# A change to a kernel

A Trainium2 kernel in Tile. Each change is traced through the code before it is run; then its result is given, and at the end why.

## The inputs

From the reference program:

~~~python
kernel_name = 'mk_adaln_attn_ffn_d1_seqx_r4_ac83b5'
~~~

The reference program's inputs, by name, type and shape:

~~~text
x: float32 [2, 1024, 256]
cond_8: float32 [2, 8]
L0_cond_W_base: float32 [256, 256]
L0_cond_b_base: float32 [256]
L0_cond_As: float32 [8, 16, 256]
L0_cond_Bs: float32 [8, 256, 16]
L0_attn_in_proj_w: float32 [1024, 256]
L0_attn_out_proj_w: float32 [256, 512]
L0_attn_conv_w_f: float32 [512, 4]
L0_attn_conv_b_f: float32 [512]
L0_attn_x_proj_w_f: float32 [48, 512]
L0_attn_dt_proj_w_f: float32 [512, 16]
L0_attn_dt_proj_b_f: float32 [512]
L0_attn_A_log_f: float32 [512, 16]
L0_attn_D_f: float32 [512]
L0_attn_conv_w_r: float32 [512, 4]
L0_attn_conv_b_r: float32 [512]
L0_attn_x_proj_w_r: float32 [48, 512]
L0_attn_dt_proj_w_r: float32 [512, 16]
L0_attn_dt_proj_b_r: float32 [512]
L0_attn_A_log_r: float32 [512, 16]
L0_attn_D_r: float32 [512]
L0_cond2_weight: float32 [8, 256, 256]
L0_cond2_mask: float32 [256, 256]
L0_cond2_bias: float32 [256]
L0_ffn_Wg: float32 [256, 8]
L0_ffn_bg: float32 [8]
L0_ffn_W1: float32 [8, 256, 1024]
L0_ffn_W2: float32 [8, 1024, 256]
L0_ffn_W3: float32 [8, 256, 1024]
~~~

## The kernel

This version passes the check below. Parts that the changes do not touch are left out, as marked.

~~~python
from contextlib import ExitStack
from functools import partial
import concourse.bass as bass
import concourse.tile as tile
from concourse import mybir
from concourse.bass import ds, ts
from concourse.masks import make_identity, make_upper_triangular
from concourse._compat import with_exitstack
F32 = mybir.dt.float32
BF16 = mybir.dt.bfloat16
I32 = mybir.dt.int32
AF = mybir.ActivationFunctionType
ALU = mybir.AluOpType
AX = mybir.AxisListType
PSUM = bass.MemoryType.PSUM
P = 128
B, L, DM = 2, 1024, 256
NT = B * L
DI, NS, DTR, DC = 512, 16, 16, 4
NE, HF = 8, 1024
TC = 512
KD = DM // P
KI = DI // P
KH = HF // P
NCH = L // TC
PADX = DC - 1
QW = 32
NI = P // QW
NG = NS // NI
NQ = DI // QW
LORA_SCALE = 2.0
# ... lines 32 to 35 left out
WBUFS = 3
ROW_B, ROW_C, ROW_DT, XROWS = 0, 32, 64, 80
# ... lines 38 to 61 left out
):
    nc = tc.nc
    const = ctx.enter_context(tc.tile_pool(name="const", bufs=1))
    ident = const.tile([P, P], F32, name="ident")
    make_identity(nc, ident)
    xT = const.tile([P, KD, NT], F32, name="xT")
    xT_src = xT_in.rearrange("(k p) t -> p k t", p=P)
    wbotT = const.tile([P, B, KD, DM], F32, name="wbotT")
    c2_bias_sb = const.tile([P, KD], F32, name="c2_bias_sb")
    moe_dram = ctx.enter_context(tc.tile_pool(name="moe_dram", bufs=1, space=bass.MemoryType.DRAM))
    yrows = moe_dram.tile([NT + P, DM], F32, name="yrows")
    xrows = moe_dram.tile([NT + P, DM], F32, name="xrows")
    xrows0 = moe_dram.tile([L, DM], F32, name="xrows0")
    in_eff = const.tile([P, B, KD, 2 * DI], F32, name="in_eff")
    xp = const.tile([P, KI, L + 2 * PADX], F32, name="xp")
    wg_sb = const.tile([P, KD, NE], F32, name="wg_sb")
    bg_sb = const.tile([P, NE], F32, name="bg_sb")
    logits = const.tile([P, NTT, NE], F32, name="logits")
    consumed = const.tile([P, NE], F32, name="consumed")
    eid = const.tile([P, WBUFS + NBLK], F32, name="eid")
    ctl = const.tile([P, 2, NBLK], I32, name="ctl")
    pair = ctx.enter_context(tc.tile_pool(name="pair", bufs=2))
    small = ctx.enter_context(tc.tile_pool(name="small", bufs=2))
    mamba = ExitStack()
# ... lines 86 to 91 stand in the diff
            dict(
                conv_w=mconst.tile([P, KI, DC], F32, name=f"conv_w_{tag}"),
                conv_b=mconst.tile([P, KI], F32, name=f"conv_b_{tag}"),
                xprojT=mconst.tile([P, KI, XROWS], F32, name=f"xprojT_{tag}"),
                dtprojT=mconst.tile([XROWS, DI], F32, name=f"dtprojT_{tag}"),
                dt_b=mconst.tile([P, KI], F32, name=f"dt_b_{tag}"),
                a=mconst.tile([P, NQ, NG], F32, name=f"a_{tag}"),
                d=mconst.tile([P, KI], F32, name=f"d_{tag}"),
# ... lines 100 to 123 stand in the diff
        for k in range(DC):
# ... lines 125 to 235 stand in the diff
        ident[0:NS, 0:NS]
        .rearrange("n (i s) -> n i s", s=NG)
# ... lines 238 to 268 stand in the diff
                ps, in_eff[:, b, k, ts(m, P)], xT[:, k, cols], start=(k == 0), stop=(k == KD - 1)
            )
    def step(product, act=(), hold=1, vector=(), pool=(), then=()):
        return dict(
            product=product,
            act=list(act),
            hold=hold,
            vector=list(vector),
            pool=list(pool),
            then=list(then),
            ready=lambda: True,
        )
    def step_in(b, c, m):
        box = {}
        def product():
            box["ps"] = bank(f"px_{b}_{c}_{m}")
            project(box["ps"], b, m, ds(b * L + c * TC, TC))
        def evict():
            nc.scalar.activation(
                xp[:, m, ds(PADX + c * TC, TC)],
                box["ps"],
                AF.Identity,
                bias=in_bias[:, m : m + 1],
            )
        return step(product, [evict])
    szs = {}
    def step_gate(i, m):
        b, rev, c = order[i]
        box = {}
        def product():
            if m == 0:
                szs[i] = pair.tile([P, KI, TC], F32, tag="sz", name=f"sz_{i}")
            box["ps"] = bank(f"pz_{i}_{m}")
            project(box["ps"], b, KI + m, ds(b * L + c * TC, TC))
        def evict():
            nc.scalar.activation(
                szs[i][:, m, :], box["ps"], AF.Identity, bias=in_bias[:, KI + m : KI + m + 1]
# ... lines 306 to 312 stand in the diff
        blk = blocks[i] = {}
        blk["xc"] = xc = pair.tile([P, KI, TC], F32, tag="xc", name=f"xc_{nm}")
        out = []
        def conv(d):
            box = {}
            def product():
                box["ps"] = bank(f"pcv_{nm}_{d}")
                for k in range(DC):
                    off = c * TC + (2 * PADX - k if rev else k)
                    nc.tensor.matmul(
                        box["ps"],
                        cdiag[:, d, k, :],
                        xp[:, d, ds(off, TC)],
                        start=(k == 0),
# ... lines 327 to 344 stand in the diff
                box["e"] = small.tile([P, TC], F32, tag=tag, name=f"silu_{tag}_{nm}")
                nc.scalar.activation(box["e"], v, AF.Exp, scale=-1.0)
            def act2():
                nc.scalar.activation(box["e"], box["e"], AF.Ln, bias=1.0)
            def act3():
                nc.scalar.activation(box["e"], box["e"], AF.Exp, scale=-1.0)
            def multiply():
                nc.gpsimd.tensor_tensor(v, v, box["e"], ALU.mult)
                blk["gated"] = blk.get("gated", 0) + counts
            return [act1, act2, act3], multiply
        def also(st, acts, multiply):
            st.setdefault("also", []).append(step(None, acts, pool=[multiply]))
        def x_proj():
# ... lines 358 to 370 stand in the diff
                nc.scalar.copy(blk["xdbl"], box["ps"][0:XROWS, :])
            def write_c():
                blk["crow"] = dram.tile([NI, NG * TC], F32, tag="crow", name=f"crow_{nm}")
                nc.sync.dma_start(
                    blk["crow"].rearrange("i (s t) -> (i s) t", s=NG),
                    blk["xdbl"][ROW_C : ROW_C + NS, :],
                )
            def read_c(s):
                if s == 0:
                    blk["c4"] = pair.tile([P, NG, TC], F32, tag="c4", name=f"c4_{nm}")
                nc.sync.dma_start(
                    blk["c4"][:, s, :],
                    blk["crow"][:, ts(s, TC)].unsqueeze(1).to_broadcast([NI, QW, TC]),
                )
            reads = [partial(read_c, s) for s in range(NG)]
# ... lines 386 to 392 stand in the diff
                nc.tensor.matmul(
                    box["ps"],
                    w["dtprojT"][ROW_DT : ROW_DT + DTR, ts(d, P)],
                    blk["xdbl"][ROW_DT : ROW_DT + DTR, :],
                    start=True,
                    stop=True,
                )
# ... lines 400 to 409 stand in the diff
                nc.scalar.activation(tile_("ev"), box["ps"], AF.Abs, bias=bias)
            def act1():
                nc.scalar.activation(box["ev"], box["ev"], AF.Exp, scale=-1.0)
            def act2():
                nc.scalar.activation(tile_("u"), box["ev"], AF.Identity, bias=1.0)
            def act3():
                nc.scalar.activation(tile_("av"), box["u"], AF.Ln)
# ... lines 417 to 443 stand in the diff
                out[d]["act"] += acts
                out[d]["pool"].append(multiply)
                if rev and d in (1, 2):
                    also(out[d], *silu(szs[i][:, d - 1, :], tags[d - 1]))
            out[-1]["hold"] = len(out[-1]["act"])
        if i + 1 < nblk and order[i + 1][1] != rev:
            out[-1]["pool"] += [partial(conv_diagonals, 1 - rev, d) for d in range(KI)]
        out.append(x_proj())
# ... lines 452 to 458 stand in the diff
        box = {}
        def product():
            assert (i, KI - 1) in taken
            box["ps"] = bank(f"po_{i}_{m}")
            for k in range(KI):
                nc.tensor.matmul(
                    box["ps"],
                    out_projT_sb[:, k, ts(m, P)],
                    ysums[c][:, k, :],
                    start=(k == 0),
                    stop=(k == KI - 1),
                )
        def evict():
            x_m = xT[:, m, ds(b * L + c * TC, TC)]
            nc.vector.tensor_tensor(x_m, x_m, box["ps"], ALU.add)
        return step(product, hold=0, vector=[evict])
    taken = set()
    states, ysums, hbs, spreads, das, quads = {}, {}, {}, {}, {}, {}
    def broadcast_b(i):
        b4 = blocks[i]["b4"] = ps_b.tile([P, NG, TC], F32, tag="b4", name=f"b4_{i}")
        for s in range(NG):
            nc.tensor.matmul(
                b4[:, s, :],
                sel[:, s].rearrange("n i c -> n (i c)"),
                blocks[i]["xdbl"][ROW_B : ROW_B + NS, :],
                start=True,
                stop=True,
            )
    def spread(j):
        i, g = divmod(j, NQ)
        rows = blocks[i]["rows"]
        assert blocks[i].get("written", 0) > g // NI, (i, g)
        out = []
        for w, tag in enumerate(("dt4", "dtx4")):
            t = ring.tile([P, TC], F32, tag=tag, name=f"{tag}_{j}")
            nc.sync.dma_start(
                t, rows[w, ts(g, QW), :].unsqueeze(0).to_broadcast([NI, QW, TC])
            )
            out.append(t)
        spreads[j] = out
    def decay(j, s):
        if j >= total:
            return
        i, g = divmod(j, NQ)
        da = das[j, s] = ps_a.tile([P, TC], F32, tag="da", name=f"da_{j}_{s}")
        a = dirs[order[i][1]]["a"]
        nc.scalar.activation(da, spreads[j][0], AF.Exp, scale=a[:, g, s : s + 1])
    def inject(j):
        i, g = divmod(j, NQ)
        b, rev, c = order[i]
        if i % NCH == 0 and g == 0:
            states[b, rev] = small.tile([P, NQ, NG], F32, tag="state", name=f"state_{i}")
        hb = hbs[j] = hpool.tile([P, NG, TC], F32, tag="hb", name=f"hb_{j}")
# ... lines 512 to 522 left out
    def scan(j, s):
        i, g = divmod(j, NQ)
        b, rev, c = order[i]
        turned = -1 if rev else 1
        h_s = hbs[j][:, s, ::turned]
        nc.vector.tensor_tensor_scan(
            h_s,
            das.pop((j, s))[:, ::turned],
            h_s,
            0.0 if i % NCH == 0 else states[b, rev][:, g, s : s + 1],
            ALU.mult,
            ALU.add,
        )
    def readout(j):
        i, g = divmod(j, NQ)
        b, rev, c = order[i]
        hb = hbs[j]
        if i % NCH != NCH - 1:
            nc.gpsimd.tensor_copy(states[b, rev][:, g, :], hb[:, :, 0 if rev else TC - 1])
        if j + 1 < total:
            nc.gpsimd.tensor_tensor(hb, hb, blocks[i]["c4"], ALU.mult)
            return
        for s in range(NG):
            eng = nc.vector if s == NG - 1 else nc.gpsimd
            eng.tensor_tensor(hb[:, s, :], hb[:, s, :], blocks[i]["c4"][:, s, :], ALU.mult)
    def add_states(group):
        i, g = divmod(group[0], NQ)
        b, rev, c = order[i]
        d = g // NI
        w, xc = dirs[rev], blocks[i]["xc"]
        if g % NI == 0:
            yp = quads[i] = ps_y.tile([P, TC], F32, tag="yp", name=f"yp_{i}_{d}")
            nc.tensor.matmul(
                yp, w["ddiag"][:, d, :], xc[:, d, :], start=True, stop=False, skip_group_check=True
# ... lines 557 to 561 left out
        yp = quads[i]
# ... lines 563 to 576 left out
    def take(i, d):
        b, rev, c = order[i]
        if not rev and d == 0:
            ysums[c] = pair.tile([P, KI, TC], F32, tag="ysum", name=f"ysum_{i}")
        yp, ysum = quads[i], ysums[c]
# ... lines 582 to 587 left out
    def last_out(m, ks):
        if m not in outs:
            if m == 0:
                outs[m] = ps_m.tile([P, TC], F32, tag="mm", name="po_last_0")
            else:
                b_left.append(ps_b.tile([P, NG, TC], F32, tag="b4", name="b_left"))
# ... lines 594 to 604 left out
    NQC = TC // P
# ... lines 606 to 665 left out
        start, evict = banked([P, NQC, NE], logits_product, partial(logits_evict, t=t), f"plog_{t}")
        out.append(step(start, hold=0, vector=[evict]))
# ... lines 668 to 751 left out
        rest = f32(n2)
# ... lines 753 to 780 left out
        box = {}
# ... lines 782 to 847 left out
        own = tiles(f32(n2 * NE), i=2, t=nt, e=NE)
        at, over, off = f32(n2), f32(n2), f32(n2)
# ... lines 850 to 870 left out
        after = tiles(f32(nb * NE), k=nb, e=NE)
        AB = [P, nb, NE]
        cols = ds(WBUFS + j0, nb)
# ... lines 874 to 936 left out
        index = index_of[ph] = const.tile([P, nb], I32, name=f"index_{ph}")
# ... lines 938 to 989 left out
    def load_weights(j):
        if j < WBUFS:
            wbufs.append(
                (
                    pair.tile([P, KD, HF], F32, tag="sz", name=f"w1_{j}"),
                    pair.tile([P, KD, HF], F32, tag="xc", name=f"w3_{j}"),
                    pair.tile([P, KH, DM], F32, tag="c4", name=f"w2_{j}"),
                )
            )
        e = nc.sync.value_load(ctl[0:1, 0, j : j + 1], min_val=0, max_val=NE - 1)
        how = {}
        if j >= WBUFS:
            how["cond"] = nc.sync.value_load(ctl[0:1, 1, j : j + 1], min_val=0, max_val=1)
        w1_sb, w3_sb, w2_sb = wbufs[j % WBUFS]
# ... lines 1004 to 1027 stand in the diff
        first = [step_in(0, 1, m) for m in range(KI)] if i == 0 else []
        out = [step_out(i - 1, m) for m in range(KD)] if i and order[i - 1][1] else []
        between = []
        if i + 1 in new:
            between += [step_in(b + 1, 1, m) for m in range(KI)]
        if i + 2 in new:
            between += [step_in(b + 1, 0, m) for m in range(KI)]
        if i + 2 < nblk and order[i + 2][1]:
# ... lines 1036 to 1038 left out
        *conv, x_proj, d0, d1, d2, d3 = steps_prepare(i + 1)
        assert len(conv) == KI
        deltas = [d0, d1, d2, d3]
        tail = []
        if i + 3 == nblk:
            tail = t01[:2]
        elif i + 2 == nblk:
            between, tail = t01[2:] + t00[:1], t00[1:2]
        rest = [x_proj]
        for st in deltas:
            rest += [st, between.pop(0) if between else None]
        return first + conv[:2] + out + conv[2:] + rest + between + tail
# ... lines 1051 to 1060 stand in the diff
            small.tile([P, TC], F32, tag=tag, name=f"route_{tag}") for tag in ("dt", "ev", "u")
        ]
        free = [0] * len(slots)
        def f32(n):
            k = next(k for k in range(len(slots)) if free[k] + n <= TC)
            free[k] += n
            return slots[k][:, free[k] - n : free[k]]
        half = small.tile([P, 2 * TC], BF16, tag="av", name="route_av")
        used = [0]
        def bf16(n):
            used[0] += n
            assert used[0] <= 2 * TC
            return half[:, used[0] - n : used[0]]
        hoff = [
            small.tile([P, NT0, P], BF16, tag=tag, name=f"hoff_0_{tag}") for tag in ("dt", "ev")
# ... lines 1076 to 1078 left out
        halves = small.tile([P, 2, DM], F32, tag="av", name="zeros")
# ... lines 1080 to 1091 left out
        def f():
            for k in keys:
                for g in r0[k]:
                    g()
# ... lines 1096 to 1105 left out
    beside(last_block, 5, sp=[zero_spare])
    beside(last_block, 0, act=[route_first])
    beside(last_block, 1, vector=run("first"))
    beside(last_block, 2, vector=run("second"))
    beside(last_block, 3, vector=run("picked", "cum"))
    beside(last_block, 4, act=run("exp"))
    beside(last_block, 5, pool=run("denominator"))
    beside(last_block, 6, vector=run("inverse", "counts", "ends"))
    beside(last_block, 7, vector=run("places"), pool=run("gates"))
    beside(last_block, 8, vector=run("blocks"))
    beside(last_block, 9, vector=run("experts"), pool=run("hot_0"))
    beside(last_block, 10, pool=run("hot_1", "values"))
    beside(last_block, 13, pool=run("index") + [lambda: gather(0, r0["xg"][:, 0, :])])
    beside(last_block, 14, pool=[lambda: gather(1, r0["xg"][:, 1, :])])
# ... lines 1120 to 1136 stand in the diff
    def begin(st):
        nonlocal held
        st["product"]()
        held = st["hold"] + len(st["vector"])
        for one in [st, *st.get("also", ())]:
            for k, f in enumerate(one["act"]):
                frees = one is st and k < st["hold"]
                act_q.append((f, frees, one if k == len(one["act"]) - 1 else None))
        vec_q.extend(st["vector"])
    def after_act(j, st):
        if st["pool"]:
            pool_q.extend((f, st if k == len(st["pool"]) - 1 else None) for k, f in enumerate(st["pool"]))
        else:
            after_pool(j, st)
    def after_pool(j, st):
        for k, f in enumerate(st["then"]):
            if f:
                sp_q.setdefault(j + (1 if st["pool"] else 1 + k), []).append(f)
    def next_act(j):
        nonlocal held
        f, frees, st = act_q.pop(0)
        f()
# ... lines 1159 to 1181 stand in the diff
        injects.pop(0)()
        if ("act", j) in takes:
# ... lines 1184 to 1190 stand in the diff
            broadcast_b(i + 1)
        if steps and (not steps[0] or not held and steps[0]["ready"]()):
# ... lines 1193 to 1198 stand in the diff
            if g0 % NI == NI - 2:
                rev0 = order[i0][1]
                takes["vec" if rev0 else "act", j + 1 if rev0 else j + 2] = partial(
                    take, i0, g0 // NI
                )
        if j + KD >= total:
            last_out(j + KD - total, range(KI - 1))
        for s in range(NG):
            scan(j, s)
# ... lines 1208 to 1215 stand in the diff
            elif s == NG - 2:
                for f in more["vector"]:
                    f()
# ... lines 1219 to 1225 stand in the diff
        for f in more["pool"]:
            f()
        readout(j)
        pin(mark)
    assert not (steps or act_q or pool_q or vec_q or sp_q or extra or takes)
    NH = HF // TC
    def hidden(j, n, xs, pa, pb, h):
        w1_sb, w3_sb, _ = wbufs[j % WBUFS]
        for w_sb, ps in ((w1_sb, pa), (w3_sb, pb)):
            for k in range(KD):
                nc.tensor.matmul(
                    ps, xs[:, k, :], w_sb[:, k, ts(n, TC)], start=(k == 0), stop=(k == KD - 1)
# ... lines 1238 to 1240 left out
    mark = len(traced)
# ... lines 1242 to 1245 left out
    pt = b_left[0][:, 0, 0:DM].rearrange("p (k t) -> p k t", k=KD)
# ... lines 1247 to 1261 left out
    moe = ctx.enter_context(tc.tile_pool(name="moe", bufs=1, **own))
    ps_ab = ctx.enter_context(tc.tile_pool(name="ps_ab", bufs=2, space=PSUM, **own))
    ps_t = ctx.enter_context(tc.tile_pool(name="ps_t", bufs=2, space=PSUM, **own))
    ps_o = ctx.enter_context(tc.tile_pool(name="ps_o", bufs=2, space=PSUM, **own))
    def scale(j):
# ... lines 1267 to 1269 left out
    def turn(j):
        xg = coming.pop(j)
        pt = ps_t.tile([P, KD, P], F32, tag="t", name=f"pxs_{j}")
# ... lines 1273 to 1283 left out
    def turn_hidden(j, h):
        hT = work.tile([P, KH, P], F32, tag="hT", name=f"hT_{j}")
        per = TC // P
        for n in range(NH):
            pt = ps_t.tile([P, per, P], F32, tag="t", name=f"phT_{j}_{n}")
            for k in range(per):
                nc.tensor.transpose(pt[:, k, :], h[n][:, ts(k, P)], ident)
            copy = nc.scalar.copy if n % 2 == 0 else nc.vector.tensor_copy
# ... lines 1292 to 1315 left out
        made.append(moe.tile([P, n], dtype, name=f"route_{len(made)}"))
# ... lines 1317 to 1343 left out
    mark = len(traced)
    for j in range(2, GATHERS):
        fetch(j)
    xs, before = r0["xs"], None
# ... lines 1348 to 1382 left out
        before = h
    second_layer(NBLK - 1, turn_hidden(NBLK - 1, before))
    pin(mark)
    yrs = [pair.tile([P, L // P, DM], F32, tag="ysum", name=f"yr_{b}") for b in range(B)]
# ... lines 1387 to 1417 left out
        xp = a[f"L0_attn_x_proj_w_{s}"]
# ... lines 1419 to 1460 left out
~~~

## The check

Each version is built for the chip and then run in the instruction-level simulator with its race detector on. The run must end, and the outputs must be finite and agree with the reference within bounds. A version can fail by a data race, a semaphore race, a deadlock, NaN or inf, wrong values, a read of memory that it has not written, or a refusal by the build. The simulator fills memory that was never written with NaN and refuses most reads of bytes that still belong to an earlier tile. Tile gives a tile its slot at its first write; tiles of one tag take their slots in the order in which the code first writes them, while other ready work may be reordered; a deadlock over slots is found when the kernel is built.

## Change 1, to the kernel above

~~~diff
--- before.py
+++ after.py
@@ -86,6 +86,8 @@
     dram = mamba.enter_context(tc.tile_pool(name="dram", bufs=2, space=bass.MemoryType.DRAM))
     mconst = mamba.enter_context(tc.tile_pool(name="mconst", bufs=1))
     in_bias = mconst.tile([P, 2 * KI], F32, name="in_bias")
+    out_projT_sb = mconst.tile([P, KI, DM], F32, name="out_projT_sb")
+    fold = mconst.tile([P, QW], F32, name="fold")
     dirs = []
     for tag, (conv_w, conv_b, xprojT, dtprojT, dt_b, a_log, d_skip) in (("f", dir_f), ("r", dir_r)):
         dirs.append(
@@ -100,24 +102,27 @@
                 ddiag=mconst.tile([P, KI, P], F32, name=f"ddiag_{tag}"),
             )
         )
-    def load_dir(rev):
+    def load_dir(rev, eng):
         conv_w, conv_b, xprojT, dtprojT, dt_b, a_log, d_skip = (dir_f, dir_r)[rev]
         w = dirs[rev]
-        nc.scalar.dma_start(w["conv_w"], conv_w.rearrange("(k p) c -> p k c", p=P))
-        nc.scalar.dma_start(w["conv_b"], conv_b)
-        nc.scalar.dma_start(w["xprojT"], xprojT.rearrange("(k p) m -> p k m", p=P))
-        nc.scalar.dma_start(w["dtprojT"][ROW_DT : ROW_DT + DTR, :], dtprojT)
-        nc.scalar.dma_start(w["dt_b"], dt_b)
+        eng.dma_start(w["conv_w"], conv_w.rearrange("(k p) c -> p k c", p=P))
+        eng.dma_start(w["conv_b"], conv_b)
+        eng.dma_start(w["xprojT"], xprojT.rearrange("(k p) m -> p k m", p=P))
+        eng.dma_start(w["dtprojT"][ROW_DT : ROW_DT + DTR, :], dtprojT)
+        eng.dma_start(w["dt_b"], dt_b)
         for i in range(NI):
-            nc.scalar.dma_start(
+            eng.dma_start(
                 w["a"][ts(i, QW)], a_log[:, ts(i, NG)].rearrange("(g c) s -> c g s", c=QW)
             )
-        nc.scalar.dma_start(w["d"], d_skip)
-    def ready_dir(rev):
+        eng.dma_start(w["d"], d_skip)
+    def ready_a(rev):
+        a = dirs[rev]["a"]
+        nc.scalar.activation(a, a, AF.Exp)
+    def ready_d(rev, ds_=range(KI)):
         w = dirs[rev]
-        nc.scalar.activation(w["a"], w["a"], AF.Exp)
-        nc.gpsimd.tensor_scalar(w["a"], w["a"], -1.0, None, ALU.mult)
-        for d in range(KI):
+        if 0 in ds_:
+            nc.gpsimd.tensor_scalar(w["a"], w["a"], -1.0, None, ALU.mult)
+        for d in ds_:
             nc.gpsimd.tensor_scalar(w["ddiag"][:, d, :], ident, w["d"][:, d : d + 1], None, ALU.mult)
     cdiag = mconst.tile([P, KI, DC, P], F32, name="cdiag")
     def conv_diagonals(rev, d):
@@ -125,111 +130,73 @@
             nc.gpsimd.tensor_scalar(
                 cdiag[:, d, k, :], ident, dirs[rev]["conv_w"][:, d, k : k + 1], None, ALU.mult
             )
-    with (
-        tc.tile_pool(name="fold_sb", bufs=1) as fsb,
-        tc.tile_pool(name="c2", bufs=1) as c2,
-        tc.tile_pool(name="fold_ps", bufs=2, space=PSUM) as fps,
-    ):
-        w_baseT_sb = fsb.tile([P, KD, DM], F32, name="w_baseT_sb")
-        asT_sb = fsb.tile([P, KD, P], F32, name="asT_sb")
-        bsT_sb = fsb.tile([P, DM], F32, name="bsT_sb")
-        crow_sb = fsb.tile([P, B], F32, name="crow_sb")
-        b_base_sb = fsb.tile([P, KD], F32, name="b_base_sb")
-        in_projT_sb = fsb.tile([P, KD, 2 * DI], F32, name="in_projT_sb")
-        nc.sync.dma_start(asT_sb, asT.rearrange("(k p) m -> p k m", p=P))
-        nc.sync.dma_start(bsT_sb, bsT)
-        nc.sync.dma_start(crow_sb, cond_rows)
-        nc.sync.dma_start(w_baseT_sb, w_baseT.rearrange("(k p) m -> p k m", p=P))
-        nc.sync.dma_start(b_base_sb, b_base)
-        load_dir(0)
-        for n in range(2):
-            nc.sync.dma_start(
-                in_projT_sb[:, :, ts(n, DI)],
-                in_projT[:, ts(n, DI)].rearrange("(k p) m -> p k m", p=P),
-            )
-            nc.sync.dma_start(xT[:, :, ds(n * TC, TC)], xT_src[:, :, ds(n * TC, TC)])
-        for d in range(KI):
-            conv_diagonals(0, d)
-        as_ps = fps.tile([P, DM], F32, tag="w", name="as_ps")
-        for k in range(KD):
-            nc.tensor.transpose(as_ps[:, ts(k, P)], asT_sb[:, k, :], ident)
-        as_sb = fsb.tile([P, DM], F32, name="as_sb")
-        nc.vector.tensor_copy(as_sb, as_ps)
-        bsT_w = fsb.tile([P, B, DM], F32, name="bsT_w")
-        w_eff = fsb.tile([P, B, KD, DM], F32, name="w_eff")
-        def effective(b):
-            nc.vector.tensor_scalar(
-                bsT_w[:, b, :], bsT_sb, crow_sb[:, b : b + 1], LORA_SCALE, ALU.mult, ALU.mult
-            )
-            for m in range(KD):
-                pw = fps.tile([P, DM], F32, tag="w", name=f"pw_{b}_{m}")
-                for k in range(KD):
-                    cols = ts(k, P)
-                    nc.tensor.matmul(
-                        pw[:, cols], bsT_w[:, b, ts(m, P)], as_sb[:, cols], start=True, stop=False
-                    )
-                    nc.tensor.matmul(
-                        pw[:, cols], w_baseT_sb[:, k, ts(m, P)], ident, start=False, stop=True
-                    )
-                nc.vector.tensor_copy(w_eff[:, b, m, :], pw)
-        def effective_in(b, n):
-            for k in range(KD):
-                pe = fps.tile([P, DI], F32, tag="e", name=f"pe_{b}_{k}_{n}")
-                for m in range(KD):
-                    nc.tensor.matmul(
-                        pe,
-                        w_eff[:, b, m, ts(k, P)],
-                        in_projT_sb[:, m, ts(n, DI)],
-                        start=(m == 0),
-                        stop=(m == KD - 1),
-                    )
-                nc.vector.tensor_copy(in_eff[:, b, k, ts(n, DI)], pe)
-        def bias_in(n):
-            pib = fps.tile([P, KI], F32, tag="w", name=f"pib_{n}")
-            for m in range(KI):
-                for k in range(KD):
-                    nc.tensor.matmul(
-                        pib[:, m : m + 1],
-                        in_projT_sb[:, k, ds(n * DI + m * P, P)],
-                        b_base_sb[:, k : k + 1],
-                        start=(k == 0),
-                        stop=(k == KD - 1),
-                    )
-            nc.vector.tensor_copy(in_bias[:, ts(n, KI)], pib)
-        effective(0)
-        effective_in(0, 0)
-        bias_in(0)
-        for b in range(B):
-            if b:
-                effective(b)
-                effective_in(b, 0)
-            effective_in(b, 1)
-        bias_in(1)
-        c2_w_sb = c2.tile([P, NE, KD, DM], F32, name="c2_w_sb")
-        c2_m_sb = c2.tile([P, KD, DM], F32, name="c2_m_sb")
-        y_sb = c2.tile([P, B * NE], F32, name="y_sb")
-        nc.sync.dma_start(y_sb, cond.partition_broadcast(P))
-        nc.sync.dma_start(c2_bias_sb, c2_bias)
-        nc.sync.dma_start(c2_m_sb, c2_maskT.rearrange("(k p) o -> p k o", p=P))
-        for k in range(KD):
-            nc.sync.dma_start(
-                c2_w_sb[:, :, k, :], c2_wT[:, ts(k, P), :].rearrange("g p o -> p g o")
-            )
-        for b in range(B):
-            wb = wbotT[:, b]
-            for g in range(NE):
-                y_bg = y_sb[:, b * NE + g : b * NE + g + 1]
-                if g == 0:
-                    nc.vector.tensor_scalar(wb, c2_w_sb[:, g], y_bg, None, ALU.mult)
-                else:
-                    nc.vector.scalar_tensor_tensor(wb, c2_w_sb[:, g], y_bg, wb, ALU.mult, ALU.add)
-            nc.vector.tensor_tensor(wb, wb, c2_m_sb, ALU.mult)
-    ready_dir(0)
-    load_dir(1)
-    out_projT_sb = mconst.tile([P, KI, DM], F32, name="out_projT_sb")
-    nc.sync.dma_start(out_projT_sb, out_projT.rearrange("(k p) m -> p k m", p=P))
-    for b in range(1, B):
-        nc.sync.dma_start(xT[:, :, ds(b * L, L)], xT_src[:, :, ds(b * L, L)])
+    own = dict(reuse_waits="tile")
+    ps_b = mamba.enter_context(tc.tile_pool(name="ps_b", bufs=1, space=PSUM, **own))
+    ps_a = mamba.enter_context(tc.tile_pool(name="ps_a", bufs=2, space=PSUM, **own))
+    ps_y = mamba.enter_context(tc.tile_pool(name="ps_y", bufs=1, space=PSUM, **own))
+    ps_m = mamba.enter_context(tc.tile_pool(name="ps_m", bufs=1, space=PSUM, **own))
+    banks_of = {"da": ps_a, "yp": ps_y, "mm": ps_m}
+    first_banks = []
+    def bank(name):
+        tag = first_banks.pop(0) if first_banks else "mm"
+        return banks_of[tag].tile([P, TC], F32, tag=tag, name=name)
+    traced = nc.cur_bb.bb.instructions
+    pinned = {}
+    def pin(start):
+        no_sync = mybir.DependencyInfo(
+            mybir.DependencyClass.NoSync, mybir.DependencyReason.DATA
+        )
+        for ins in traced[start:]:
+            if ins.engine in pinned:
+                tc.add_manual_dep(ins, pinned[ins.engine], no_sync, reason="in order")
+            pinned[ins.engine] = ins.name
+    mark = len(traced)
+    early = ExitStack()
+    c2 = early.enter_context(tc.tile_pool(name="c2", bufs=1))
+    fsb = early.enter_context(tc.tile_pool(name="fold_sb", bufs=1))
+    c2_w_sb = c2.tile([P, NE, KD, DM], F32, name="c2_w_sb")
+    c2_m_sb = c2.tile([P, KD, DM], F32, name="c2_m_sb")
+    y_sb = c2.tile([P, B * NE], F32, name="y_sb")
+    w_baseT_sb = fsb.tile([P, KD, DM], F32, name="w_baseT_sb")
+    asT_sb = fsb.tile([P, KD, P], F32, name="asT_sb")
+    bsT_sb = fsb.tile([P, DM], F32, name="bsT_sb")
+    crow_sb = fsb.tile([P, B], F32, name="crow_sb")
+    b_base_sb = fsb.tile([P, KD], F32, name="b_base_sb")
+    as_sb = fsb.tile([P, DM], F32, name="as_sb")
+    bsT_w = fsb.tile([P, B, DM], F32, name="bsT_w")
+    in_projT_sb = pair.tile([P, KD, 2 * DI], F32, tag="sz", name="in_projT_sb")
+    w_eff = pair.tile([P, 2, B, KD, DM], F32, tag="ysum", name="w_eff")[:, 0]
+    def load_half(n):
+        nc.sync.dma_start(
+            in_projT_sb[:, :, ts(n, DI)],
+            in_projT[:, ts(n, DI)].rearrange("(k p) m -> p k m", p=P),
+        )
+    def load_x(t0, n):
+        nc.sync.dma_start(xT[:, :, ds(t0, n)], xT_src[:, :, ds(t0, n)])
+    nc.sync.dma_start(asT_sb, asT.rearrange("(k p) m -> p k m", p=P))
+    nc.sync.dma_start(bsT_sb, bsT)
+    nc.sync.dma_start(crow_sb, cond_rows)
+    nc.sync.dma_start(w_baseT_sb, w_baseT.rearrange("(k p) m -> p k m", p=P))
+    nc.sync.dma_start(b_base_sb, b_base)
+    load_dir(0, nc.scalar)
+    load_half(0)
+    load_x(0, TC)
+    nc.sync.dma_start(y_sb, cond.partition_broadcast(P))
+    nc.sync.dma_start(c2_bias_sb, c2_bias)
+    for g in range(NE):
+        nc.sync.dma_start(c2_w_sb[:, g], c2_wT[g].rearrange("(k p) o -> p k o", p=P))
+    nc.sync.dma_start(c2_m_sb, c2_maskT.rearrange("(k p) o -> p k o", p=P))
+    load_half(1)
+    load_x(TC, TC)
+    nc.gpsimd.memset(xp[:, :, 0:PADX], 0.0)
+    nc.gpsimd.memset(xp[:, :, PADX + L : L + 2 * PADX], 0.0)
+    ON_PE = 1
+    for d in (ON_PE, 0, 2, 3):
+        conv_diagonals(0, d)
+    for b in range(B):
+        nc.vector.tensor_scalar(
+            bsT_w[:, b, :], bsT_sb, crow_sb[:, b : b + 1], LORA_SCALE, ALU.mult, ALU.mult
+        )
     sel = dirs[0]["dtprojT"][0:NS, :].rearrange("n (s i c) -> n s i c", s=NG, i=NI)
     nc.vector.tensor_copy(
         sel.rearrange("n s i c -> n i s c"),
@@ -238,31 +205,72 @@
         .unsqueeze(3)
         .to_broadcast([NS, NI, NG, QW]),
     )
-    fold = mconst.tile([P, QW], F32, name="fold")
     nc.vector.tensor_reduce(fold, ident.rearrange("p (i c) -> p c i", c=QW), AX.X, ALU.add)
-    nc.sync.dma_start(wg_sb, wg.rearrange("(k p) e -> p k e", p=P))
-    nc.sync.dma_start(bg_sb, bg.partition_broadcast(P))
-    own = dict(reuse_waits="tile")
-    hpool = mamba.enter_context(tc.tile_pool(name="hpool", bufs=4, **own))
-    ring = mamba.enter_context(tc.tile_pool(name="ring", bufs=3, **own))
-    ps_b = mamba.enter_context(tc.tile_pool(name="ps_b", bufs=1, space=PSUM, **own))
-    ps_a = mamba.enter_context(tc.tile_pool(name="ps_a", bufs=2, space=PSUM, **own))
-    ps_y = mamba.enter_context(tc.tile_pool(name="ps_y", bufs=1, space=PSUM, **own))
-    ps_m = mamba.enter_context(tc.tile_pool(name="ps_m", bufs=1, space=PSUM, **own))
+    first_banks += ["yp"]
+    as_ps = bank("as_ps")[:, 0:DM]
+    for k in range(KD):
+        nc.tensor.transpose(as_ps[:, ts(k, P)], asT_sb[:, k, :], ident)
+    nc.vector.tensor_copy(as_sb, as_ps)
+    def effective_product(b, m, pw):
+        for k in range(KD):
+            cols = ts(k, P)
+            nc.tensor.matmul(
+                pw[:, cols], bsT_w[:, b, ts(m, P)], as_sb[:, cols], start=True, stop=False
+            )
+            nc.tensor.matmul(
+                pw[:, cols], w_baseT_sb[:, k, ts(m, P)], ident, start=False, stop=True
+            )
+    def in_product(b, k, n, pe):
+        for m in range(KD):
+            nc.tensor.matmul(
+                pe,
+                w_eff[:, b, m, ts(k, P)],
+                in_projT_sb[:, m, ts(n, DI)],
+                start=(m == 0),
+                stop=(m == KD - 1),
+            )
+    def bias_product(n, pib):
+        for m in range(KI):
+            for k in range(KD):
+                nc.tensor.matmul(
+                    pib[:, m : m + 1],
+                    in_projT_sb[:, k, ds(n * DI + m * P, P)],
+                    b_base_sb[:, k : k + 1],
+                    start=(k == 0),
+                    stop=(k == KD - 1),
+                )
+    wbot = [(b, g) for g in range(NE) for b in range(B)] + [(b, NE) for b in range(B)]
+    def make_wbot(n):
+        for b, g in [wbot.pop(0) for _ in range(n)]:
+            wb = wbotT[:, b]
+            if g == NE:
+                nc.vector.tensor_tensor(wb, wb, c2_m_sb, ALU.mult)
+                continue
+            y_bg = y_sb[:, b * NE + g : b * NE + g + 1]
+            if g == 0:
+                nc.vector.tensor_scalar(wb, c2_w_sb[:, g], y_bg, None, ALU.mult)
+            else:
+                nc.vector.scalar_tensor_tensor(wb, c2_w_sb[:, g], y_bg, wb, ALU.mult, ALU.add)
+    first_banks += ["da", "da", "mm", "yp", "da"]
+    for m in range(KD):
+        pw = bank(f"pw_0_{m}")[:, 0:DM]
+        effective_product(0, m, pw)
+        nc.vector.tensor_copy(w_eff[:, 0, m, :], pw)
+    for k in range(KD):
+        pe = bank(f"pe_0_{k}_0")
+        in_product(0, k, 0, pe)
+        (nc.vector.tensor_copy, nc.scalar.copy)[k](in_eff[:, 0, k, 0:DI], pe)
+    pib = bank("pib_0")[:, 0:KI]
+    bias_product(0, pib)
+    nc.vector.tensor_copy(in_bias[:, 0:KI], pib)
+    ready_a(0)
+    ready_d(0)
+    AHEAD = 2
     order = []
     for b in range(B):
         order += [(b, 0, c) for c in range(NCH)] + [(b, 1, c) for c in reversed(range(NCH))]
     nblk = len(order)
     total = nblk * NQ
-    starting = True
-    turn_no = [0]
-    def bank(name):
-        turn_no[0] += 1
-        if starting and turn_no[0] % 3:
-            return ps_a.tile([P, TC], F32, tag="da", name=name)
-        return ps_m.tile([P, TC], F32, tag="mm", name=name)
-    nc.gpsimd.memset(xp[:, :, 0:PADX], 0.0)
-    nc.gpsimd.memset(xp[:, :, PADX + L : L + 2 * PADX], 0.0)
     def project(ps, b, m, cols):
         for k in range(KD):
             nc.tensor.matmul(
@@ -306,7 +314,7 @@
             )
         return step(product, [evict])
     blocks = {}
-    def steps_prepare(i):
+    def steps_prepare(i, spares={}):
         b, rev, c = order[i]
         w = dirs[rev]
         nm = f"{b}_{rev}_{c}"
@@ -327,18 +335,10 @@
                         stop=(k == DC - 1),
                     )
             def evict():
-                done = nc.scalar.activation(
-                    xc[:, d, :],
-                    box["ps"],
-                    AF.Silu if starting else AF.Identity,
-                    bias=w["conv_b"][:, d : d + 1],
+                nc.scalar.activation(
+                    xc[:, d, :], box["ps"], AF.Identity, bias=w["conv_b"][:, d : d + 1]
                 )
-                if starting and d == KI - 1:
-                    exp_and_log_after(done)
             return step(product, [evict])
-        def exp_and_log_after(done):
-            with tc.issue_after(done.ins):
-                nc.scalar.preload_act_table_set("natural_log_exp_and_others")
         def silu(v, tag, counts=0):
             box = {}
             def act1():
@@ -358,13 +358,14 @@
             box = {}
             def product():
                 box["ps"] = bank(f"pd_{nm}")
-                for k in range(KI):
+                ks = FIRST_TURN if i == 0 else range(KI)
+                for k in ks:
                     nc.tensor.matmul(
                         box["ps"][0:XROWS, :],
                         w["xprojT"][:, k, :],
                         xc[:, k, :],
-                        start=(k == 0),
-                        stop=(k == KI - 1),
+                        start=(k == ks[0]),
+                        stop=(k == ks[-1]),
                     )
             def evict():
                 blk["xdbl"] = small.tile([XROWS, TC], F32, tag="xdbl", name=f"xdbl_{nm}")
@@ -386,7 +387,7 @@
             st = step(product, [evict], then=[write_c, None, *reads])
             st["ready"] = lambda: blk.get("gated") == KI
             return st
-        def delta(d):
+        def delta(d, spare=None):
             box = {}
             def product():
                 box["ps"] = bank(f"pt_{nm}_{d}")
@@ -400,10 +401,12 @@
                 if d == 0:
                     blk["rows"] = dram.tile([2, DI, TC], F32, tag="rows", name=f"rows_{nm}")
             def tile_(tag):
+                if spare:
+                    box[tag] = spare[:, ("dt", "u", "ev", "av").index(tag), :]
+                    return box[tag]
                 box[tag] = small.tile([P, TC], F32, tag=tag, name=f"{tag}_{nm}_{d}")
                 return box[tag]
             bias = w["dt_b"][:, d : d + 1]
-            adder = nc.vector if starting and d < 2 else nc.gpsimd
             def evict1():
                 nc.scalar.activation(tile_("dt"), box["ps"], AF.Relu, bias=bias)
             def evict2():
@@ -417,27 +420,30 @@
             def act4():
                 nc.scalar.activation(box["u"], box["u"], AF.Identity, bias=-1.0)
             def add1():
-                adder.tensor_tensor(box["ev"], box["ev"], box["u"], ALU.subtract)
+                nc.gpsimd.tensor_tensor(box["ev"], box["ev"], box["u"], ALU.subtract)
             def add2():
-                adder.tensor_tensor(box["av"], box["av"], box["ev"], ALU.add)
+                nc.gpsimd.tensor_tensor(box["av"], box["av"], box["ev"], ALU.add)
             def add3():
-                adder.tensor_tensor(box["dt"], box["dt"], box["av"], ALU.add)
+                nc.gpsimd.tensor_tensor(box["dt"], box["dt"], box["av"], ALU.add)
             def add4():
-                adder.tensor_tensor(box["u"], box["dt"], xc[:, d, :], ALU.mult)
+                nc.gpsimd.tensor_tensor(box["u"], box["dt"], xc[:, d, :], ALU.mult)
             def write1():
                 nc.sync.dma_start(blk["rows"][0, ts(d, P), :], box["dt"])
             def write2():
                 blk["wrote"] = nc.sync.dma_start(blk["rows"][1, ts(d, P), :], box["u"])
                 blk["written"] = d + 1
-            return step(
-                product,
-                [evict1, evict2, act1, act2, act3, act4],
-                hold=2,
-                pool=[add1, add2, add3, add4],
-                then=[write1, write2],
+            return dict(
+                step(
+                    product,
+                    [evict1, evict2, act1, act2, act3, act4],
+                    hold=2,
+                    pool=[add1, add2, add3, add4],
+                    then=[write1, write2],
+                ),
+                box=box,
             )
         out += [conv(d) for d in range(KI)]
-        if not starting:
+        if i:
             tags = ("ev", "u", "av", "dt")
             for d, tag in enumerate(tags):
                 acts, multiply = silu(xc[:, d, :], tag, 1)
@@ -452,7 +458,7 @@
         if rev:
             for d in (2, 3):
                 also(out[-1], *silu(szs[i][:, d, :], tags[d]))
-        out += [delta(d) for d in range(KI)]
+        out += [delta(d, spares.get(d)) for d in range(KI)]
         return out
     def step_out(i, m):
         b, rev, c = order[i]
@@ -1004,24 +1010,108 @@
         nc.sync.dma_start(w1_sb, w1[ds(e, 1)].rearrange("o (k p) h -> p (o k) h", p=P), **how)
         nc.sync.dma_start(w3_sb, w3[ds(e, 1)].rearrange("o (k p) h -> p (o k) h", p=P), **how)
         nc.sync.dma_start(w2_sb, w2[ds(e, 1)].rearrange("o (k p) m -> p (o k) m", p=P), **how)
-    with tc.high_priority():
-        last = []
-        for st in [step_in(0, 0, m) for m in range(KI)] + steps_prepare(0):
-            st["product"]()
-            for f in st["act"] + st["pool"]:
-                f()
-            if st["pool"]:
-                for f in st["then"]:
-                    f()
+    FIRST_TURN = (2, 3, 0, ON_PE)
+    px_first = ps_b.tile([P, KI, TC], F32, tag="b4", name="px_first")
+    for m in FIRST_TURN:
+        project(px_first[:, m, :], 0, m, ds(0, TC))
+        nc.scalar.activation(
+            xp[:, m, ds(PADX, TC)], px_first[:, m, :], AF.Identity, bias=in_bias[:, m : m + 1]
+        )
+    spares = {
+        d: pair.tile([P, 4, TC], F32, tag=tag, name=f"first_dt_{d}") for d, tag in ((2, "c4"), (3, "sz"))
+    }
+    first_block = steps_prepare(0, spares)
+    blk, w = blocks[0], dirs[0]
+    xc = blk["xc"]
+    make_wbot(4)
+    for d in FIRST_TURN[:-1]:
+        for k in range(DC):
+            taps, tap = xp[:, d, ds(k, TC)], w["conv_w"][:, d, k : k + 1]
+            if k == 0:
+                nc.vector.tensor_scalar(xc[:, d, :], taps, tap, None, ALU.mult)
             else:
-                last += [f for f in st["then"] if f]
-            if blocks[0].get("written") == 2 and last:
-                with tc.issue_after(blocks[0]["wrote"].ins):
-                    for f in last:
-                        f()
-                last = []
-    starting = False
-    ready_dir(1)
+                nc.vector.scalar_tensor_tensor(
+                    xc[:, d, :], taps, tap, xc[:, d, :], ALU.mult, ALU.add
+                )
+        nc.scalar.activation(xc[:, d, :], xc[:, d, :], AF.Silu, bias=w["conv_b"][:, d : d + 1])
+    first_banks += ["da", "mm", "da", "da"]
+    pcv = bank("pcv_first")
+    for k in range(DC):
+        nc.tensor.matmul(
+            pcv, cdiag[:, ON_PE, k, :], xp[:, ON_PE, ds(k, TC)], start=(k == 0), stop=(k == DC - 1)
+        )
+    done = nc.scalar.activation(
+        xc[:, ON_PE, :], pcv, AF.Silu, bias=w["conv_b"][:, ON_PE : ON_PE + 1]
+    )
+    with tc.issue_after(done.ins):
+        nc.scalar.preload_act_table_set("natural_log_exp_and_others")
+    x_proj, d0, d1, d2, d3 = first_block[KI:]
+    x_proj["product"]()
+    for f in x_proj["act"]:
+        f()
+    write_c, _, *read_c = x_proj["then"]
+    write_c()
+    make_wbot(6)
+    d0["product"]()
+    pt = d0["box"]["ps"]
+    t0 = {
+        k: small.tile([P, TC], F32, tag=k, name=f"first_{k}") for k in ("dt", "ev", "u", "av")
+    }
+    bias = w["dt_b"][:, 0:1]
+    nc.scalar.activation(t0["ev"], pt, AF.Abs, bias=bias)
+    nc.scalar.activation(t0["ev"], t0["ev"], AF.Exp, scale=-1.0)
+    nc.scalar.activation(t0["av"], t0["ev"], AF.Ln, bias=1.0)
+    nc.vector.tensor_scalar(t0["dt"], pt, bias, 0.0, ALU.add, ALU.max)
+    nc.vector.tensor_scalar(t0["u"], t0["ev"], 1.0, 1.0, ALU.add, ALU.subtract)
+    nc.vector.tensor_tensor(t0["ev"], t0["ev"], t0["u"], ALU.subtract)
+    nc.vector.tensor_tensor(t0["dt"], t0["dt"], t0["ev"], ALU.add)
+    nc.vector.tensor_tensor(t0["dt"], t0["dt"], t0["av"], ALU.add)
+    nc.vector.tensor_tensor(t0["u"], t0["dt"], xc[:, 0, :], ALU.mult)
+    d0["box"].update(t0)
+    for f in d0["then"]:
+        f()
+    d1["product"]()
+    broadcast_b(0)
+    for f in d1["act"]:
+        f()
+    first_banks += ["da", "da"]
+    for st in (d2, d3):
+        st["product"]()
+        for f in st["act"][: st["hold"]]:
+            f()
+    def effective_1(ps):
+        for m in range(KD):
+            effective_product(1, m, ps[:, ts(m, DM)])
+    rest = [
+        (partial(bias_product, 1), in_bias[:, KI : 2 * KI]),
+        (effective_1, w_eff[:, 1].rearrange("p m c -> p (m c)")),
+    ]
+    rest += [(partial(in_product, 0, k, 1), in_eff[:, 0, k, DI : 2 * DI]) for k in range(KD)]
+    for n in range(2):
+        rest += [
+            (partial(in_product, 1, k, n), in_eff[:, 1, k, ts(n, DI)]) for k in range(KD)
+        ]
+    def rest_product(n):
+        product, out = rest.pop(0)
+        first_banks.append(n)
+        ps = bank(f"rest_{len(rest)}")[:, 0 : out.shape[-1]]
+        product(ps)
+        return lambda: nc.scalar.copy(out, ps)
+    evicts = [rest_product(n) for n in ("mm", "yp")]
+    make_wbot(len(wbot))
+    early.close()
+    hpool = mamba.enter_context(tc.tile_pool(name="hpool", bufs=4, **own))
+    ring = mamba.enter_context(tc.tile_pool(name="ring", bufs=3, **own))
+    for j in range(AHEAD):
+        spread(j)
+    for f in read_c:
+        f()
+    evicts[0]()
+    decay(0, 0)
+    decay(0, 1)
+    evicts[1]()
+    rest_acts = [rest_product(n) for n in ("mm", "yp")]
+    pin(mark)
     def background(i):
         b, rev, c = order[i]
         new = [k for k in range(1, nblk) if order[k][0] != order[k - 1][0]]
@@ -1051,10 +1141,20 @@
     t01, t00, t11 = (steps_rows(t) for t in (1, 0, NCH + 1))
     extra = {}
     def beside(i, g, **what):
-        at = extra.setdefault(i * NQ + g, dict(sp=[], act=[], vector=[], pool=[]))
+        at = extra.setdefault(i * NQ + g, dict(sp=[], act=[], pe=[], vector=[], pool=[]))
         for k, fs in what.items():
             at[k] += fs
     beside(5, 0, pool=[routing_constants])
+    beside(0, 2, sp=[lambda: load_dir(1, nc.sync)])
+    beside(0, 5, act=[lambda: ready_a(1)], pool=[lambda: ready_d(1, (0, 1))])
+    beside(0, 6, pool=[lambda: ready_d(1, (2, 3))])
+    for k in range(2):
+        beside(0, 5 + k, sp=[partial(load_x, L + k * TC, TC)])
+    def load_last():
+        nc.sync.dma_start(out_projT_sb, out_projT.rearrange("(k p) m -> p k m", p=P))
+        nc.sync.dma_start(wg_sb, wg.rearrange("(k p) e -> p k e", p=P))
+        nc.sync.dma_start(bg_sb, bg.partition_broadcast(P))
+    beside(0, 8, sp=[load_last])
     r0 = {}
     def route_first():
         slots = [
@@ -1120,17 +1220,6 @@
     for k in range(4):
         beside(last_block, 11 + k, sp=[partial(load_first, k)])
     beside(last_block, 14, sp=[lambda: load_weights(1)])
-    traced = nc.cur_bb.bb.instructions
-    pinned = {}
-    def pin(start):
-        no_sync = mybir.DependencyInfo(
-            mybir.DependencyClass.NoSync, mybir.DependencyReason.DATA
-        )
-        for ins in traced[start:]:
-            if ins.engine in pinned:
-                tc.add_manual_dep(ins, pinned[ins.engine], no_sync, reason="in order")
-            pinned[ins.engine] = ins.name
-    AHEAD = 2
     ACT_CAP, POOL_CAP = 4, 2
     steps, held = [], 0
     act_q, pool_q, vec_q, takes, sp_q = [], [], [], {}, {}
@@ -1159,23 +1248,22 @@
         held -= frees
         if st:
             after_act(j, st)
-    mark = len(traced)
-    broadcast_b(0)
-    for j in range(AHEAD):
-        spread(j)
-    decay(0, 0)
-    decay(0, 1)
-    pin(mark)
+    act_q += [(f, False, None) for f in rest_acts]
+    pool_q += [(f, d1 if f is d1["pool"][-1] else None) for f in d1["pool"]]
+    for st in (d2, d3):
+        act_q += [(f, False, st if f is st["act"][-1] else None) for f in st["act"][st["hold"] :]]
+    START = 1
+    beside(0, 0, pe=[partial(rest_product, n) for n in ("mm", "yp")])
     for j in range(total):
         mark = len(traced)
         i, g = divmod(j, NQ)
-        if g == 0:
+        if j == max(START, i * NQ):
             steps += background(i)
         for f in sp_q.pop(j, ()):
             f()
         if j + AHEAD < total:
             spread(j + AHEAD)
-        more = extra.pop(j, dict(sp=[], act=[], vector=[], pool=[]))
+        more = extra.pop(j, dict(sp=[], act=[], pe=[], vector=[], pool=[]))
         for f in more["sp"]:
             f()
         injects = inject(j)
@@ -1184,7 +1272,7 @@
             act_q.insert(0, (takes.pop(("act", j)), False, None))
         for _ in range(min(ACT_CAP, len(act_q))):
             next_act(j)
-        late = min(2, len(act_q))
+        late = [partial(next_act, j)] * min(2, len(act_q))
         for f in more["act"]:
             f()
         if g == NQ - 1 and i + 1 < nblk:
@@ -1193,6 +1281,8 @@
             st = steps.pop(0)
             if st:
                 begin(st)
+        if more["pe"]:
+            late = [f() for f in more["pe"]]
         if j and g % 2 == 0:
             add_states((j - 2, j - 1))
             i0, g0 = divmod(j - 2, NQ)
@@ -1208,8 +1298,7 @@
             if injects:
                 injects.pop(0)()
             if s >= NG - 2 and late:
-                next_act(j)
-                late -= 1
+                late.pop(0)()
             decay(j + (s + 2) // NG, (s + 2) % NG)
             if s == 1 and ("vec", j) in takes:
                 takes.pop(("vec", j))()
@@ -1219,7 +1308,9 @@
             elif s == NG - 1 and vec_q:
                 vec_q.pop(0)()
                 held -= 1
-        for f, st in [pool_q.pop(0) for _ in range(min(POOL_CAP, len(pool_q)))]:
+        if rest:
+            act_q[0:0] = [(rest_product(n), False, None) for n in ("mm", "yp")]
+        for f, st in [pool_q.pop(0) for _ in range(min(POOL_CAP if j else 2 * POOL_CAP, len(pool_q)))]:
             f()
             if st:
                 after_pool(j, st)
~~~

### Trace

1. The hunks, in order.
   - Constants: the `mconst` tiles `out_projT_sb` and `fold` move up.
   - `load_dir` takes an engine. `ready_dir` splits into `ready_a` (ACT) and `ready_d` (Pool).
   - The fold block is rewritten with pools `c2` and `fold_sb` under `early`. `in_projT_sb` goes on tag `sz`, `w_eff` on tag `ysum`, and its products go on the PSUM tags `yp`, `da`, `mm` through `first_banks`.
   - `steps_prepare` loses its `starting` paths and gains `spares`. `x_proj` takes the order `FIRST_TURN` for block 0.
   - Block 0 is prepared by hand. `px_first` takes tag `b4`; spares take `c4` and `sz`.
   - `rest` holds eight leftover products.
   - `beside` gains `pe`, and loads of the second direction go into `extra`.
   - The main loop starts with `act_q` and `pool_q` filled, and background steps begin at `START = 1` instead of j=0.

2. Do the `first_banks` pops match their pushes? "yp" goes to `as_ps`. The list da, da, mm, yp, da goes to two `pw`, two `pe`, `pib`. The list da, mm, da, da goes to `pcv`, `pd`, d0, d1. Then da, da goes to d2, d3. Each `rest_product` appends one and pops one. The list is empty at every boundary, so later `bank` calls give "mm". PSUM holds 4 + 2 + 1 + 1 = 8 banks.

3. Does any `da` reuse lack its reader? d2 reuses d0's slot after `Abs` and the Vector `ALU.add, ALU.max` are written. d3 reuses d1's slot after `for f in d1["act"]`. `decay(0, 0)` and `decay(0, 1)` reuse d2 and d3, whose two hold activations precede them. `mm` and `yp`: `evicts[0]()` and `evicts[1]()` come before `rest_acts`. No cycle shows here.

4. `rest` arithmetic: 2 + 2 + 4 = 8 entries. Two go to `evicts`, two to `rest_acts`, two to `pe` at j=0, two to `if rest:` at the end of j=0. At j=0 four `next_act` calls empty both `rest_acts` before the `pe` products, and `late` evicts those at s=2 and s=3. The last two evict at the front of j=1, before the first `step_in` takes "mm" and before `add_states` takes "yp" at j=2.

5. `w_eff` and `in_projT_sb`: is a slot taken over early? `in_projT_sb` is the first `sz`, `first_dt_3` the second, and the first gate tile comes around j=12, after the last `in_product`. `w_eff` is [P,2,2,2,256] fp32 = 8 KiB, the size of a `ysum` tile. `make_wbot` runs 4 + 6 + 8 = 18 entries, which is `wbot`'s length. `px_first` is read by four activations before `broadcast_b(0)` reuses `b4`.

6. Now the schedule, since `START = 1` moves every block-1 step. Queues at j=0: `act_q` is r, r, four of d2, four of d3; `pool_q` is d1's four.
   - j=0: r, r and two of d2 run. All four of d1's adds run (`2 * POOL_CAP`), so its writes land in `sp_q[1]`, and `spread(4)` at j=2 finds written = 2.
   - j=1: the two rest evictions and d2's last two run, then `late` runs two of d3. `steps += background(0)`; step_in 0 begins.
   - j=2: d3's last two and the first `step_in` eviction run. step_in 1 begins.
   - j=3 and j=4: step_in 2 and 3 begin. d2's writes come at j=3, d3's at j=5, both before the spreads that need them (j=6, j=10).

7. The list is `first` (4 steps), four convs, then `x_proj`. One step is popped per j, so conv 0..3 begin at j=5, 6, 7, 8. For i=1 each conv carries an eviction plus three silu activations, and a Pool `multiply`.
   - j=6: `take` (set at j=4 for j+2) is put in front, then three of conv 0. Its last runs in `late`. The multiply gives gated = 1.
   - j=7: conv 1's four, gated = 2. j=8: conv 2's four, gated = 3.
   - j=9: conv 3's four run in `next_act`, but its `multiply` runs in the Pool loop at the end of j=9.

   At j=9 the test `steps[0]["ready"]()`, that is `blk.get("gated") == KI`, sees 3. `x_proj` therefore begins at j=10.

8. When does `x_proj` evict? At j=10 `act_q` holds only the take, and `late` is computed before `begin`, so it is empty. The eviction runs at j=11. `x_proj` has no pool work, so `after_pool(11, st)` places entry k at `j + 1 + k`: `write_c` at 12, None at 13, and the four reads (k=2..5) at 14, 15, 16, 17.

9. Is j=17 soon enough for the last `read_c`? Block 1 starts at j = 16 (NQ = 16). `readout(16)` does `nc.gpsimd.tensor_tensor(hb, hb, blocks[i]["c4"], ALU.mult)` over the whole [P,4,TC] tile. `sp_q.pop(16)` has issued slices 0, 1, 2 only. Slice 3 is first written by code traced at j=17, after this read. Tile draws dependencies from the traced accesses, so no wait can place that write ahead of the read.

10. The count must be resolved against the passing version. There the steps began at j=0: conv 3 at j=7, gated = 4 at the end of j=8, `x_proj` at j=9, eviction at j=10 behind the take, reads at 13, 14, 15, 16. The last one was issued at the head of j=16, before `readout(16)`. The old schedule fitted with nothing spare, and one iteration of delay breaks it.

11. Does an assertion stop the trace earlier? d0 of block 1 begins at j=11, its six activations run at j=12 (four plus two late), and its adds at the ends of j=12 and j=13. Its writes go to `sp_q[14]`, served before `spread(16)` in the same iteration, so `written` is 1 > 0 and the assert holds. d1's writes come at j=17, before `spread(20)` at j=18. `broadcast_b(1)` at j=15 has `xdbl` from j=11. The build reaches the faulty read without an assert.

12. What do those bytes hold? Tag `c4` has two slots: `first_dt_2` first, block 0's `c4` second, block 1's `c4` third, back in the first slot. `first_dt_2` is also [P,4,TC], and its index 3 is "av", written by d2's `Ln`. So slice 3 of block 1's tile still holds the delta scratch of an earlier tile, finite and foreign.

13. The remaining additions: `load_dir(1, nc.sync)` at j=2 precedes `ready_a(1)` at j=5 and the diagonals. `load_x` for the second batch at j=5 and 6 precedes its projections. `load_last` at j=8 precedes `step_out`. Pool operations added are in SBUF, and each added Vector operation has at most one PSUM tensor. The lines of `inject` are left out; they do not change when `c4` is filled.

14. Weighing: the only certain fault is `readout(16)` reading slice 3 of block 1's `c4` before its DMA is issued, and it holds on every schedule because Pool's instruction is traced first. The simulator should refuse that read as bytes of an earlier tile. Wrong values would follow if it were let through. The forecast is a failure by reading a tile part not yet written.

Verdict before the run: it reads memory that it has not written, or goes out of bounds (chance of passing: 7 in 100).

### Result

The version read memory that it had not written, or went out of bounds.

~~~text
RuntimeError: Attempt to read data for sbuf tensor c4_0_0_1_914 (id: 129) accessed memory that's potentially conflicting with
  - first_dt_2_252 (line 1021, id: 57)
~~~

## Trying a fix

Step 9 found this fault: `c4_0_0_1` is block 1's tile, and `first_dt_2` is the earlier owner of its slot (step 12). The repair has to issue all four `read_c` calls by j=16. Dropping the None of block 1 does so. A gate step in the idle turn at j=9 keeps the delay out of block 2.

~~~diff
--- before.py
+++ after.py
@@ -385,5 +385,6 @@
                 )
             reads = [partial(read_c, s) for s in range(NG)]
-            st = step(product, [evict], then=[write_c, None, *reads])
+            gap = [] if i == 1 else [None]
+            st = step(product, [evict], then=[write_c, *gap, *reads])
             st["ready"] = lambda: blk.get("gated") == KI
             return st
@@ -1135,7 +1136,9 @@
         elif i + 2 == nblk:
             between, tail = t01[2:] + t00[:1], t00[1:2]
-        rest = [x_proj]
+        rest = [between.pop(0), x_proj] if i == 0 else [x_proj]
         for st in deltas:
             rest += [st, between.pop(0) if between else None]
+        if i == 0 and rest[-1] is None:
+            rest.pop()
         return first + conv[:2] + out + conv[2:] + rest + between + tail
     t01, t00, t11 = (steps_rows(t) for t in (1, 0, NCH + 1))
~~~

Block 1's eviction stays at j=11, so `write_c` goes to 12 and the reads to 13 through 16, the last before `readout(16)`. The write and the reads remain ordered by their DRAM tile. The gate list likely has four entries; moving one forward lets block 2's steps begin at j=18 as before. The remaining risks are a miscounted queue in block 2 and a second fault hidden behind this read, such as a slot deadlock or a bound in the start-up code. Chance of passing: 77 in 100.

The patched version passed the check.

The check confirms the cure of block 1's read: its reads now issue at j=13 to 16. The patched version was not run on a chip. The patch gives up block 1's empty turn between write and reads. Moving the gate forward and popping the trailing None were not tested alone, so their need is unproven; both rest on the partly left-out `between` list.

## Why change 1 failed

The rule is order in the trace: a reader is made to wait for a load only when the load is traced before it, so every slice of `c4` has to be issued before the `readout` of the block's first iteration. Since `sp_q` is served only at the head of an iteration, that head is the last chance. In the passing kernel nothing but the count of iterations gave this, with none to spare; no assert guarded it. The fault would show on a chip too (read from the code, not run): the multiply precedes the load in program order, so slice 3 would supply leftover delta scratch, giving wrong values.

The trace in hindsight. The forecast was right. Step 9 decided it, with the counts of steps 7 and 8, which hold when recounted. Step 10's old schedule also recounts, and the message confirms the slot order of step 12.

Step 5's "around j=12" and step 11's "d1's writes come at j=17" rest on the partly left-out `between` list, and step 13 on the unseen part of `inject`; none of them bears on the fault. The failing run settles that the build reaches the read without an assert. The patched version passed, so the check found no second fault behind this one.

To carry over. When a change delays the start of a software-pipelined step queue, recount the iteration in which each queued load is issued against the iteration of its first reader, including placeholder entries such as `None`. A load traced after its reader gets no wait that could put it first.
